# A change to a kernel

A Trainium2 kernel in raw Bass. Each change is traced through the code before it is run; then its result is given, and at the end why.

## The inputs

The reference program's inputs, by name, type and shape:

~~~text
L0_attn_a_x: float32 [8, 512, 256]
L0_attn_a_Wq: float32 [256, 1024]
L0_attn_a_Wk: float32 [256, 2048]
L0_attn_a_Wv: float32 [256, 2048]
L0_attn_a_Wb: float32 [256, 16]
L0_attn_a_Wa: float32 [256, 8]
L0_attn_a_A_log: float32 [8]
L0_attn_a_dt_bias: float32 [8]
L0_attn_a_conv_q_w: float32 [1024, 1, 4]
L0_attn_a_conv_k_w: float32 [2048, 1, 4]
L0_attn_a_conv_v_w: float32 [2048, 1, 4]
L0_attn_a_Wg: float32 [256, 1024]
L0_attn_a_norm_w: float32 [128]
L0_attn_a_Wo: float32 [1024, 256]
L0_attn_b_Wq: float32 [256, 2048]
L0_attn_b_Wk: float32 [256, 512]
L0_attn_b_Wv: float32 [256, 512]
L0_attn_b_Wg: float32 [2048, 4]
L0_attn_b_Wd: float32 [512, 4]
L0_attn_b_Wo: float32 [2048, 256]
L0_ffn_W1: float32 [512, 256]
L0_ffn_b1: float32 [512]
L0_ffn_W2: float32 [512, 512]
L0_ffn_b2: float32 [512]
L0_ffn_W3: float32 [256, 512]
L0_ffn_b3: float32 [256]
~~~

## The kernel

This version passes the check below. Parts that the changes do not touch are left out, as marked.

~~~python
from contextlib import ExitStack
import numpy as np
import concourse.bass as bass
from concourse import mybir
ACT = mybir.ActivationFunctionType
ALU = mybir.AluOpType
F32 = mybir.dt.float32
F32R = mybir.dt.float32r
AX_X = mybir.AxisListType.X
P = 128
B, L, D = 8, 512, 256
KD = D // P
TT = L // P
H = 8
NJ = 2
C = 64
NC = L // C
CONV = 4
NAB = H * NJ + H
# ... lines 20 to 25 left out
LEVELS = (4, 5, 6)
SM = 1 << LEVELS[0]
NSM = NC * P // SM
CONSTS = {}
_at = 0
# ... lines 31 to 37 stand in the diff
def constants():
    m = np.zeros((P, NCONST), np.float32)
    def put(name, a):
        lo, hi = CONSTS[name]
        m[:a.shape[0], lo:hi] = a
    r, t = np.arange(P), np.arange(C)
    put("ident", np.eye(P))
    put("ones", np.ones((P, P)))
    twice = lambda a: np.tile(a, (2, 1))
    put("le_rep", twice(t[:, None] <= r[None, :] // NJ))
    put("gt_rep", twice(t[:, None] > r[None, :] // NJ))
    put("pick0", 2 * t[:, None] == r[None, :])
    put("pick1", 2 * t[:, None] + 1 == r[None, :])
    put("le", twice(t[:, None] <= t[None, :]))
# ... lines 52 to 63 stand in the diff
    tile = np.arange(TT)
    tails = (tile[:, None] > tile[None, :TT - 1]).astype(np.float32)
    put("tails", np.tile(tails.reshape(1, -1), (P, 1)))
    put("tail_count", np.tile((L - P * (tile + 1))[None, :], (P, 1)))
    put("pick_group", np.repeat(np.eye(HKV), P, axis=1))
    return m
class Chain:
    def __init__(self, eng, sem):
        self.eng, self.sem, self.n, self.base = eng, sem, 0, 0
    def link(self, ins):
        self.n += 1
        ins.then_inc(self.sem, 1)
        self.eng.wait_ge(self.sem, self.base + self.n)
    def mark(self, ins):
        self.n += 1
        ins.then_inc(self.sem, 1)
# ... lines 80 to 82 left out
def build_tables(nc, io, sems):
    BH = B * H
    with ExitStack() as ctx:
        def sb(name, shape, dtype=F32):
            return ctx.enter_context(nc.sbuf_tensor(name, shape, dtype))
        def ps(name, shape):
            return ctx.enter_context(nc.psum_tensor(name, shape, F32))
        const = sb("t_const", [P, NCONST])
        cc = {k: const[:, lo:hi] for k, (lo, hi) in CONSTS.items()}
# ... lines 92 to 110 left out
        tab = sb("t_tab", [P, BH, 5, NC])
# ... lines 112 to 183 left out
                            mm = nc.tensor.transpose(ps_x[:, k, m * P:(m + 1) * P], xn[:, m, k * P:(k + 1) * P], cc["ident"])
# ... lines 185 to 239 left out
        def _(dve):
# ... lines 241 to 245 left out
            with dve.Fori(0, B // 2) as pair:
                for par in (0, 1):
# ... lines 248 to 259 left out
                    for m in range(TT):
                        ins = V.tensor_scalar(xn[:, m, :], x[par][:, m, :], mv[:, m, 0:1], rstd[:, m:m + 1], ALU.subtract, ALU.mult)
# ... lines 262 to 297 left out
def delta_rule(nc, io, sems):
    with ExitStack() as ctx:
        def sb(name, shape, dtype=F32):
            return ctx.enter_context(nc.sbuf_tensor(name, shape, dtype))
        def ps(name, shape):
            return ctx.enter_context(nc.psum_tensor(name, shape, F32))
        def some(n, name, shape, dtype=F32):
            return [sb(f"{name}{i}", shape, dtype) for i in range(n)]
        HC = NC // 2
        QN = 4
        const = sb("g_const", [P, NCONST])
        cc = {k: const[:, lo:hi] for k, (lo, hi) in CONSTS.items()}
        levels = cc["levels"].rearrange("p (l n) -> p l n", l=len(LEVELS))
# ... lines 311 to 315 left out
        tab = some(2, "g_tab", [P, 5, NC])
        ctab = some(QN, "g_ctab", [P, 2, NC])
        conv = some(2, "g_conv", [P, L])
        kT = some(QN, "g_kT", [P, L, NJ])
        vT = sb("g_vT", [P, L, NJ])
        qT = sb("g_qT", [P, L])
        sq = sb("g_sq", [P, NC, P])
        sqq = sb("g_sqq", [P, TT, P])
        ss, rk2, rk, bk2, bk = (sb(f"g_{n}", [P, NC]) for n in ("ss", "rk2", "rk", "bk2", "bk"))
        ssq = sb("g_ssq", [P, TT])
        qden = some(QN, "g_qden", [P, TT])
        kend = some(QN, "g_kend", [P, NC, P])
# ... lines 328 to 335 stand in the diff
        rep = sb("g_rep", [P, 3, P], F32R)
        gsum = sb("g_gsum", [P, 2, NC, C], F32R)
# ... lines 338 to 340 left out
        S = some(2, "g_S", [P, P])
# ... lines 342 to 347 left out
        small = sb("g_small", [NSM, SM, SM])
        prod = sb("g_prod", [NSM, SM, SM])
# ... lines 350 to 356 stand in the diff
        s = sems
# ... lines 358 to 377 stand in the diff
        pairs = lambda t: t.rearrange("p (i e) n -> p i e n", e=2)
        def chunks_of(name):
            ap = io[name]
            return bass.AP(tensor=ap.tensor, offset=ap.offset, ap=[[P, P], [P * P + P, NC], [1, P]])
        def blocks_of(name):
# ... lines 383 to 390 stand in the diff
        def units(eng, turn):
            with eng.Fori(0, B // 2) as i:
# ... lines 393 to 398 left out
        def _(sp):
            sp.dma_start(const[:], io["consts"]).then_inc(s["d_const"], 16)
            sp.dma_start(norm_w[:], io["norm_w"]).then_inc(s["d_const"], 16)
            def store(u):
                sp.wait_ge(s["d_oT"], u + 1)
                sp.dma_start(io["oT_d"][bass.ds(u, 1)].rearrange("a p l -> p (a l)"), oT[:]).then_inc(s["d_store"], 16)
            def rows(b):
                for i, piece in enumerate((x_hi, x_lo)):
                    sp.dma_start(piece[:].rearrange("p k l -> p (k l)").bitcast(F32),
                                 io["xs_d"][bass.ds(b, 1), i:i + 1].rearrange("a i p n -> p (a i n)")).then_inc(s["d_x"], 16)
            def tables(u, par):
                sp.dma_start(tab[par][:].rearrange("p k c -> p (k c)"), io["tab_d"][:, bass.ds(u, 1), :].rearrange("p a k -> p (a k)")).then_inc(s[f"d_tab{par}"], 16)
# ... lines 411 to 414 left out
            def turn(u, q, pair, b, hp):
                par = q % 2
                store(u)
                sp.wait_ge(s["d_bv"], 2 * u + 2)
# ... lines 419 to 421 left out
                sp.wait_ge(s["d_L"], 2 * u + 4)
                sp.dma_start(chunks_of("lower_d"), Lm[par][:]).then_inc(s["d_Ls"], 16)
                sp.wait_ge(s["d_Ls"], 16 * u + 16)
                sp.dma_start(small[:], blocks_of("lower_d")).then_inc(s["d_D"], 16)
                if hp * QN + q == H - 1:
                    sp.wait_ge(s["d_proj"], NB * u + NB + 1)
                    rows(b + 1)
                sp.wait_ge(s["d_X"], u + 1)
                for i, name in enumerate(("low_d", "upp_d")):
# ... lines 431 to 439 stand in the diff
            tap_rows(0, 0)
            tables(0, 0)
            rows(0)
# ... lines 443 to 445 left out
            for name in ("low_d", "upp_d"):
                ap = io[name]
                zeros = bv[0][:].rearrange("p c n -> p (c n)")
                sp.dma_start(bass.AP(tensor=ap.tensor, offset=ap.offset, ap=[[NC * P, P], [1, NC * P]]), zeros).then_inc(s["d_blank"], 16)
                sp.dma_start(bass.AP(tensor=ap.tensor, offset=ap.offset + NC * P * P, ap=[[NC, P], [1, NC]]), zeros[:, 0:NC]).then_inc(s["d_blank"], 16)
# ... lines 451 to 460 left out
        def _(pe):
            M = nc.tensor
            ident = cc["ident"]
            def project(u, par, n, pieces=(0, 1)):
                terms = [(a[par], c, k) for k in range(KD) for a, c in ((w_hi, x_hi), (w_hi, x_lo), (w_lo, x_hi))]
                for i, (a, c, k) in enumerate(terms):
                    if k not in pieces:
                        continue
# ... lines 469 to 513 stand in the diff
            def spread_read(u):
                M.matmul(dmt_b[:], rep[:, 2, :], gsum[:, 0], start=True, stop=True).then_inc(s["d_dm"], 1)
            def spread_start(u):
                pe.wait_ge(s["d_exp"], 3 * u + 1)
                M.matmul(gam_b[:], rep[:, 0, :], gsum[:, 0], start=True, stop=True).then_inc(s["d_dm"], 1)
            def chain_ks(u, q, c):
                pe.wait_ge(s["d_S"], (NC - 1) * u + c)
                keys = kT[(q + 2) % QN][:].rearrange("p (c t) j -> p c (t j)", c=NC)
                M.matmul(chn[:, 0, :], keys[:, c, :], S[c % 2][:], start=True, stop=True).then_inc(s["d_ks"], 1)
# ... lines 523 to 529 stand in the diff
            def chain_s(u, q, c, made, ready=None):
                if c == 0:
                    pe.wait_ge(s["d_kend"], 2 * made - 1)
                    pe.wait_ge(s["d_qg"], made)
                    pe.wait_ge(s["d_at"], made)
                    pe.wait_ge(s["d_on"], u + 1)
                pe.wait_ge(s["d_us"], NC * u + c + 1)
                if c < NC - 1:
                    M.matmul(chn[:, 2, :], kend[(q + 2) % QN][:, c, :], us[:], start=True, stop=True).then_inc(s["d_ds"], 1)
# ... lines 539 to 545 stand in the diff
                    mm.then_inc(s["d_o"], 1)
            def turn(u, q, pair, b, hp, own=True, inverse=True):
                par = q % 2
# ... lines 549 to 558 stand in the diff
                    for c in range(hf * HC, (hf + 1) * HC):
                        mm = M.matmul(dst[:, c, :], keys(kT[q])[:, c, :], qT[:, c * C:(c + 1) * C], start=True, stop=True)
# ... lines 561 to 564 left out
                chain_u(u, par, 0)
                if own:
                    pe.wait_ge(s["d_bv"], 2 * u + 1)
                    project(u, par, V0, (0,))
                chain_s(u, q, 0, made)
# ... lines 570 to 572 left out
                if own:
                    pe.wait_ge(s["d_bv"], 2 * u + 2)
# ... lines 575 to 605 left out
                chain_u(u, par, 4)
                if own:
                    pe.wait_ge(s["d_silu"], 5 * u + 6)
                    pe.wait_ge(s["d_kend"], 2 * u + 3)
                    pe.wait_ge(s["d_ksq"], 2 * u + 1)
                    read_out(0)
                chain_s(u, q, 4, made)
                if own:
                    read_out(1).then_inc(s["d_kq"], 1)
                if inverse:
# ... lines 616 to 693 stand in the diff
                mm.then_inc(s["d_ot"], 1)
            pe.wait_ge(s["d_const"], 32)
# ... lines 696 to 699 left out
            spread_start(0)
# ... lines 701 to 707 left out
            turn(UNITS + 1, 1, None, None, None, own=False, inverse=False)
        @block.scalar
        def _(act):
            A = nc.scalar.activation
            def silu(u, q, n):
                act.wait_ge(s["d_conv"], 5 * u + TURN[n] + 2)
                dst = {K0: kT[q][:, :, 0], K1: kT[q][:, :, 1], V0: vT[:, :, 0], V1: vT[:, :, 1], QB: qT[:]}[n]
                if n == K0:
                    act.wait_ge(s["d_o"], u + 1)
                A(dst, conv[TURN[n] % 2][:], ACT.Silu).then_inc(s["d_silu"], 1)
            def first_tap(u, par, n):
                act.wait_ge(s["d_silu"], 5 * u + TURN[n] + 1)
                act.wait_ge(s["d_proj"], NB * u + 1 + TURN[n] + 1)
                A(conv[TURN[n] % 2][:], BANK[n][:], ACT.Copy, scale=taps[par][:, n, CONV - 1:CONV]).then_inc(s["d_tap"], 1)
# ... lines 722 to 733 stand in the diff
            def decay_read(u, par):
                act.wait_ge(s["d_dm"], 3 * u + 2)
                A(dmt[par][:].rearrange("p c n -> p (c n)"), dmt_b[:], ACT.Exp).then_inc(s["d_exp"], 1)
            def decay_start(u, par):
                act.wait_ge(s["d_dm"], 3 * u + 3)
                A(gam[par][:], gam_b[:], ACT.Exp).then_inc(s["d_exp"], 1)
            def squares(u, hf):
                act.wait_ge(s["d_ktr"], 2 * u + 1 + hf)
                for c in range(hf * HC, (hf + 1) * HC):
                    ins = A(sq[:, c, :], by_chunk(ktr_b[hf])[:, c - hf * HC, :], ACT.Square, accum_out=ss[:, c:c + 1])
                ins.then_inc(s["d_ksq"], 1)
            def turn(u, q, pair=None, b=None, hp=None, own=True, inverse=True):
# ... lines 746 to 765 left out
                if own:
                    act.wait_ge(s["d_proj"], NB * u + 1 + NB)
                    act.wait_ge(s["d_oT"], u + 1)
                    A(gate[q][:], BANK[GB][:], ACT.Silu).then_inc(s["d_gate"], 1)
                copy_u(u, 5)
                if own:
# ... lines 772 to 781 stand in the diff
                    decay_start(u + 1, 1 - par)
                copy_u(u, 7)
                if own:
                    act.wait_ge(s["d_rk2"], u + 1)
                    A(rk[:], rk2[:], ACT.Sqrt).then_inc(s["d_rk"], 1)
# ... lines 787 to 794 stand in the diff
                    act.wait_ge(s["d_qtr"], u + 1)
                    for m in range(TT):
                        ins = A(sqq[:, m, :], by_chunk(qtr_b)[:, m, :], ACT.Square, accum_out=ssq[:, m:m + 1])
                    ins.then_inc(s["d_qsq"], 1)
                    act.wait_ge(s[f"d_w{1 - par}"], 16 * (pair + par) + 16)
                    first_tap(u + 1, 1 - par, K0)
                    A(tiny[:], tiny[:], ACT.Silu)
            act.wait_ge(s["d_wr"], 16)
            A(w_hi[0][:], w_raw[:], ACT.Copy).then_inc(s["d_whi"], 1)
# ... lines 804 to 813 left out
        def _(dve):
# ... lines 815 to 818 left out
            def convolve(u, par, n, first, last):
                y, x = conv[TURN[n] % 2], BANK[n]
                for k in range(first, last):
# ... lines 822 to 824 left out
                    else:
                        dve.wait_ge(ch.sem, ch.base + conv_link[0])
                    ins = V.scalar_tensor_tensor(out=y[:, k:L], in0=x[:, 0:L - k], scalar=tap, in1=y[:, k:L], op0=ALU.mult, op1=ALU.add)
                    if k < CONV - 1:
                        conv_link[0] = ch.mark(ins)
# ... lines 830 to 857 stand in the diff
                                       op0=ALU.mult, op1=ALU.add).then_inc(s["d_R"], 1)
            def chain_S(u, q, c):
                dve.wait_ge(s["d_ds"], (NC - 1) * u + c + 1)
                if c == 0:
                    ins = V.tensor_copy(S[1][:], chn[:, 2, :])
                else:
                    ins = V.scalar_tensor_tensor(out=S[(c + 1) % 2][:], in0=S[c % 2][:], scalar=ctab[(q + 2) % QN][:, 1, c:c + 1], in1=chn[:, 2, :],
                                                 op0=ALU.mult, op1=ALU.add)
                ins.then_inc(s["d_S"], 1)
            def lower(u, par, hf):
# ... lines 868 to 875 stand in the diff
            def turn(u, q, pair=None, b=None, hp=None, own=True, inverse=True, base=None):
                ch.turn(u * PER + PRE if base is None else base)
# ... lines 878 to 917 left out
                    convolve(u, par, V1, 1, 2)
                chain_R(u, q, 5)
# ... lines 920 to 969 stand in the diff
                                       op0=ALU.mult, op1=ALU.mult).then_inc(s["d_oT"], 1)
                if own:
                    dve.wait_ge(s["d_qsq"], u + 2)
                    V.tensor_scalar(qden[q][:], ssq[:], NORM_GUARD, P * LN_EPS, ALU.max, ALU.mult)
                if own and PER != ch.n:
                    raise ValueError(f"links of one turn: {ch.n}")
            for t in (oT, *kT, *kend, *bv, *U):
                V.memset(t[:], 0.0)
# ... lines 978 to 983 stand in the diff
            convolve(0, 0, K0, 1, 2)
            units(dve, turn)
            turn(UNITS, 0, own=False)
            turn(UNITS + 1, 1, own=False, inverse=False, base=UNITS * PER + PRE + LAST)
        @block.gpsimd
        def _(pool):
            G = nc.gpsimd
            ch = Chain(pool, s["d_sub"])
            STEPS = 2 * (SM - 2) + 2
            def sums(u, pair, par):
                pool.wait_ge(s[f"d_tab{par}"], 16 * pair + 16)
                g = tab[par][:, 4, :].unsqueeze(2).to_broadcast([P, NC, C])
                G.tensor_tensor(gsum[:, 0], g, cc["le"].unsqueeze(1).to_broadcast([P, NC, C]), ALU.mult)
                G.tensor_tensor(gsum[:, 1], g, cc["gt"].unsqueeze(1).to_broadcast([P, NC, C]), ALU.mult).then_inc(s["d_gm"], 1)
# ... lines 998 to 1005 left out
            def substitute(u):
# ... lines 1007 to 1014 left out
                ch.link(G.tensor_tensor(prod[:], small[:], block_of("below"), ALU.mult))
                G.tensor_tensor(inv[:, 0], prod[:], block_of("unit"), ALU.add)
                G.tensor_tensor(inv[:, 1], prod[:].rearrange("p i j -> p j i"), block_of("unit"), ALU.add).then_inc(s["d_X"], 1)
            def turn(u, q, pair, b, hp):
# ... lines 1019 to 1022 left out
                G.tensor_tensor(dmt[par][:], dmt[par][:], cc["reach"].unsqueeze(1).to_broadcast([P, NC, C]), ALU.mult).then_inc(s["d_dp"], 1)
# ... lines 1024 to 1027 left out
                G.tensor_tensor(dm[:], dm[:], bc(bk2[:]), ALU.mult).then_inc(s["d_dp"], 1)
# ... lines 1029 to 1035 left out
                G.tensor_tensor(own_half(qg[par]), span(qT), span(gam[par]), ALU.mult).then_inc(s["d_qg"], 1)
# ... lines 1037 to 1051 left out
            sums(0, 0, 0)
            units(pool, turn)
# ... lines 1054 to 1060 stand in the diff
        def sb(name, shape, dtype=F32):
            return ctx.enter_context(nc.sbuf_tensor(f"{p}_{name}", shape, dtype))
        def ps(name, shape):
            return ctx.enter_context(nc.psum_tensor(f"{p}_{name}", shape, F32))
# ... lines 1065 to 1067 left out
        ident = sb("ident", [P, P])
# ... lines 1069 to 1089 left out
        rows = lambda ap: ap.rearrange("a (m p) d -> p (a m) d", p=P)
# ... lines 1091 to 1104 left out
        def _(sp):
            def load(b, par):
                sp.dma_start(x[par][:], rows(io[src][bass.ds(b, 1)])).then_inc(s[f"x{par}"], 16)
# ... lines 1108 to 1148 left out
        def _(pe):
            M = nc.tensor
# ... lines 1151 to 1215 left out
        def _(act):
            A = nc.scalar.activation
# ... lines 1218 to 1235 left out
            def second(b, n):
# ... lines 1237 to 1286 left out
        def _(dve):
# ... lines 1288 to 1291 left out
            def norm(b, par):
# ... lines 1293 to 1302 left out
                for m in range(TT):
                    ins = V.bn_aggr(mv[:, m, :], stats[:, m, :])
# ... lines 1305 to 1328 left out
            def turn(b, par, first, more):
                second = lambda n: low(b, n, h2_hi, h2_lo, "h2_hi", "h2_lo")
# ... lines 1331 to 1388 left out
def attention(nc, io, sems, src, dst):
    with ExitStack() as ctx:
        def sb(name, shape, dtype=F32):
            return ctx.enter_context(nc.sbuf_tensor(f"a_{name}", shape, dtype))
        def ps(name, shape):
            return ctx.enter_context(nc.psum_tensor(f"a_{name}", shape, F32))
# ... lines 1395 to 1398 left out
        cc = {k: const[:, lo:hi] for k, (lo, hi) in CONSTS.items()}
        ident = cc["ident"]
# ... lines 1401 to 1423 left out
        one, ones = sb("one", [P, P]), sb("ones", [P, P], F32R)
# ... lines 1425 to 1434 left out
        first = [0, L, 2 * L - P, 3 * L - 3 * P]
# ... lines 1436 to 1447 left out
        def _(sp):
            rows = lambda ap: ap.rearrange("a (m p) d -> p (a m) d", p=P)
# ... lines 1450 to 1508 left out
        def _(pe):
            M = nc.tensor
# ... lines 1511 to 1556 left out
            def turn_probs(t, g, fresh=False):
# ... lines 1558 to 1562 left out
                for k in range(TT):
                    bank, at = place[k]
# ... lines 1565 to 1568 left out
            def values(t, n, g, bp, fresh=False):
                j = G * t + g
                pe.wait_ge(s["pta"], 2 * j + 2)
                pe.wait_ge(s["ptv"], j + 1)
                if not fresh:
                    pe.wait_ge(s["oT"], j)
                at = slice(n * P, (n + 1) * P)
                for k in range(TT):
                    mm = M.matmul(out[:, k * P:L], v[bp][:, k, at], pt[g % 2][:, first[k]:first[k] + L - k * P], start=(k == 0), stop=(k == TT - 1))
                mm.then_inc(s["pv"], 1)
# ... lines 1579 to 1845 left out
                V.tensor_tensor(q_lo[g % 2][:], pa[:], q_hi[g % 2][:], ALU.subtract).then_inc(s["qT"], 1)
            def key(t, tp_):
                dve.wait_ge(s["k_hi"], t + 1)
                V.tensor_tensor(k_lo[tp_][:], pa[:], k_hi[tp_][:], ALU.subtract).then_inc(s["kT"], 1)
# ... lines 1850 to 1952 left out
            V.tensor_copy(ones[:], one[:]).then_inc(s["one"], 1)
# ... lines 1954 to 1997 left out
                Gp.tensor_tensor(dg[:], cc["ident"].unsqueeze(1).to_broadcast([P, TAIL, P]), fl[:].unsqueeze(2).to_broadcast([P, TAIL, P]),
                                 ALU.mult).then_inc(s["dg"], 1)
# ... lines 2000 to 2079 left out
~~~

## The check

Each version is built for the chip and then run in the instruction-level simulator with its race detector on. The run must end, and the outputs must be finite and agree with the reference within bounds. A version can fail by a data race, a semaphore race, a deadlock, NaN or inf, wrong values, a read of memory that it has not written, or a refusal by the build. The simulator fills memory that was never written with NaN and refuses most reads of bytes that still belong to an earlier tile.

## Change 1, to the kernel above

~~~diff
--- before.py
+++ after.py
@@ -31,7 +31,7 @@
 for _name, _width in (("ident", P), ("ones", P), ("le_rep", P), ("gt_rep", P), ("pick0", P), ("pick1", P),
                       ("le", C), ("gt", C), ("reach", C), ("levels", len(LEVELS) * C), ("causal", P),
                       ("tails", TT * (TT - 1)), ("tail_count", TT), ("pick_group", HKV * P),
-                      ("below", SM * SM), ("unit", SM * SM)):
+                      ("below", SM * SM), ("unit", SM * SM), ("first", SM)):
     CONSTS[_name] = (_at, _at + _width)
     _at += _width
 NCONST = _at
@@ -52,12 +52,13 @@
     put("gt", twice(t[:, None] > t[None, :]))
     put("reach", r[:, None] // NJ <= t[None, :])
     lev = np.zeros((P, len(LEVELS), C), np.float32)
-    lev[0:C, -1, :] = -1.0
+    lev[:, -1, :] = -1.0
     for i, l in enumerate(LEVELS[:-1]):
         s = 1 << l
         for at in range(0, P, 2 * s):
             lev[at:at + s, i, 0:s] = -1.0
     put("levels", lev.reshape(P, len(LEVELS) * C))
+    put("first", r[:, None] % (2 * SM) == np.arange(SM)[None, :])
     put("below", np.tile(-np.tril(np.ones((SM, SM)), -1).reshape(1, -1), (P, 1)))
     put("unit", np.tile(np.eye(SM).reshape(1, -1), (P, 1)))
     put("causal", np.where(r[None, :] <= r[:, None], 3.0e38, NEG))
@@ -328,8 +329,10 @@
         bv = some(2, "g_bv", [P, NC, P])
         U = some(2, "g_U", [P, NC, P])
         T = sb("g_T", [P, NC, P])
+        T2 = sb("g_T2", [P, HC, C])
         Lm = some(2, "g_L", [P, NC, P])
-        nu = sb("g_nu", [P, NC, C])
+        nu0, nu1 = sb("g_nu0", [P, NC, 2 * SM]), sb("g_nu1", [P, NC, 2 * SM])
+        nu2 = sb("g_nu2", [P, HC, C])
         dm = sb("g_dm", [P, NC, C])
         dmt = some(2, "g_dmt", [P, NC, C])
         gam = some(2, "g_gam", [P, L])
@@ -350,7 +353,7 @@
         inv = sb("g_inv", [NSM, 2, SM, SM])
         scrap = sb("g_scrap", [P, 32])
         tiny = sb("g_tiny", [P, 1])
-        lev = [ps(f"g_lev{i}", [P, HC, P]) for i in (0, 1)]
+        lev = ps("g_lev", [P, 2, HC, P])
         r = [ps(f"g_r{i}", [P, L]) for i in range(4)]
         chn = ps("g_chn", [P, TT, P])
         ob = ps("g_ob", [P, TT, P])
@@ -358,20 +361,18 @@
         UNITS = B * H
         BANK = {K0: r[0], K1: r[1], V0: r[2], QB: r[3], V1: r[2], GB: r[3]}
         TURN = {K0: 0, K1: 1, V0: 2, QB: 3, V1: 4, GB: 5}
-        ktr_b, vtr_b, gram_b = (r[0], r[1]), (r[2], r[3]), lev
+        ktr_b, vtr_b = (r[0], r[1]), (r[2], r[3])
         kq_b, qtr_b = r[0], r[1]
         dm_b, dmt_b, gam_b = r[3], r[2], r[3]
         def by_chunk(bank, n=P):
             return bank[:].rearrange("p (c n) -> p c n", n=n)
         def half(m, hf):
             return m[:, hf * HC:(hf + 1) * HC, :]
-        def blk(m, l, second):
-            size = 1 << l
-            return m.rearrange("p c (n k) -> p c n k", k=2 * size)[:, :, :, second * size:(second + 1) * size]
-        QUADS = (slice(0, C), slice(C, P))
-        BLOCKS = {l: [slice(i, i + (2 << l)) for i in range(0, P, 2 << l)] for l in LEVELS[:-1]}
-        def packed(m, l):
-            return m.rearrange("p c (n k) -> p c n k", k=1 << l)
+        def parity(m):
+            return m[:].rearrange("p (c e) n -> p e c n", e=2)
+        QUAD = [slice(i, i + 2 * SM) for i in range(0, P, 2 * SM)]
+        def home(i, c):
+            return i ^ 2 if c % 2 else i
         def own_half(m):
             ap = m[:, :, 0:C]
             return bass.AP(tensor=ap.tensor, offset=ap.offset, ap=[list(ap.ap[0]), [2 * P, NC // 2], [P + C, 2], [1, C]])
@@ -383,8 +384,6 @@
             ap = io[name]
             return bass.AP(tensor=ap.tensor, offset=ap.offset, ap=[[SM * P + SM, NSM], [P, SM], [1, SM]])
         NLV = len(LEVELS)
-        NL2 = 2 * NLV
-        NT2 = 2 * (NLV - 1)
         START = {"d_proj": 1, "d_conv": 1, "d_silu": 2, "d_gate": 2, "d_store": 1, "d_kend": 2, "d_qg": 1, "d_at": 1, "d_on": 1,
                  "d_oT": 1, "d_U": 1, "d_L": 2, "d_bv": 2, "d_qsq": 1, "d_o": 2, "d_TU": 1, "d_zero": 1}
         block = ctx.enter_context(nc.Block())
@@ -431,9 +430,12 @@
                     sp.dma_start(blocks_of(name), inv[:, i]).then_inc(s["d_XT"], 16)
                 sp.wait_ge(s["d_wlo"], u + 2)
                 weights(hp * QN + q + 2)
-                sp.wait_ge(s["d_un"], NL2 * u + NL2)
+                sp.wait_ge(s["d_un"], NLV * u + NLV - 1)
                 sp.wait_ge(s["d_XT"], 32 * u + 32)
-                sp.dma_start(T[:], chunks_of("low_d")).then_inc(s["d_TU"], 16)
+                rows_T = chunks_of("low_d").rearrange("p (c e) n -> p e c n", e=2)
+                sp.dma_start(parity(T)[:, 0], rows_T[:, 0]).then_inc(s["d_TU"], 16)
+                for to, of in ((slice(0, C), slice(C, P)), (slice(C, P), slice(0, C))):
+                    sp.dma_start(parity(T)[to, 1], rows_T[of, 1]).then_inc(s["d_TU"], 16)
                 sp.wait_ge(s["d_u"], NC * u + NC)
                 sp.dma_start(U[par][:], chunks_of("upp_d")).then_inc(s["d_TU"], 16)
             weights(0)
@@ -469,45 +471,69 @@
                     mm = M.matmul(BANK[n][:], a[:, k, n, :], c[:, k, :], start=(i == 0), stop=(i == len(terms) - 1))
                 if KD - 1 in pieces:
                     mm.then_inc(s["d_proj"], 1)
-            def transposes(bank, src, n, sem, ready=None):
+            def transposes(bank, src, n, sem):
                 dst = by_chunk(bank)
                 for c in range(n):
-                    if ready and c == n - 1:
-                        ready()
                     mm = M.transpose(dst[:, c, :], src(c), ident)
                 mm.then_inc(sem, 1)
-            def lev_nu(u, o, li, hf, own):
-                l = LEVELS[li]
-                for c in range(HC):
-                    if li == NLV - 1:
-                        mm = M.matmul(lev[hf][0:C, c, C:P], Lm[o][C:P, hf * HC + c, 0:C], U[o][C:P, hf * HC + c, C:P], start=True, stop=True)
-                        continue
-                    for r in BLOCKS[l]:
-                        mm = M.matmul(lev[hf][r, c, 0:1 << l], Lm[o][r, hf * HC + c, r], U[o][r, hf * HC + c, r.start + (1 << l):r.stop], start=True, stop=True)
+            def have_inverse(u, own):
+                pe.wait_ge(s["d_TU"], 64 * u + 1)
+                if own:
+                    pe.wait_ge(s["d_L"], 2 * u + 4)
+            def have_mask(u, li):
+                pe.wait_ge(s["d_nus"], NLV * u + li + 1)
+            def have_copy(u, li):
+                pe.wait_ge(s["d_Tc"], 2 * u + li + 1)
+            def have_U(u, li):
+                pe.wait_ge(s["d_U"], NLV * u + li + 2)
+            def nu_small(u, o):
+                for p in range(HC):
+                    for c in (2 * p, 2 * p + 1):
+                        for i, at_ in enumerate(QUAD):
+                            mm = M.matmul(lev[QUAD[home(i, c)], c % 2, p, 0:SM], Lm[o][at_, c, at_], U[o][at_, c, at_.start + SM:at_.stop], start=True, stop=True)
                 mm.then_inc(s["d_nu"], 1)
-            def have_inverse(u, own):
-                pe.wait_ge(s["d_TU"], 32 * u + 1)
-                if own:
-                    pe.wait_ge(s["d_L"], 2 * u + 4)
-            def have_copy(u, li, hf):
-                pe.wait_ge(s["d_Tc"], NT2 * u + 2 * (li - 1) + hf + 1)
-            def have_mask(u, li, hf):
-                pe.wait_ge(s["d_nus"], NL2 * u + 2 * li + hf + 1)
-            def lev_un(u, li, hf):
-                for c in range(HC):
-                    if li == NLV - 1:
-                        mm = M.matmul(lev[hf][0:C, c, 0:C], T[0:C, hf * HC + c, 0:C], nu[0:C, hf * HC + c, :], start=True, stop=True)
-                        continue
-                    l = LEVELS[li]
-                    for r in BLOCKS[l]:
-                        mm = M.matmul(lev[hf][r, c, 0:1 << l], T[r, hf * HC + c, r], nu[r, hf * HC + c, 0:1 << l], start=True, stop=True)
+            def un_small(u):
+                for p in range(HC):
+                    for c in (2 * p, 2 * p + 1):
+                        for i, at_ in enumerate(QUAD):
+                            h = QUAD[home(i, c)]
+                            M.matmul(lev[at_, c % 2, p, SM:2 * SM], T[h, c, at_], nu0[h, c, SM:2 * SM], start=True, stop=True)
+                for p in range(HC):
+                    for c in (2 * p, 2 * p + 1):
+                        for i in (0, 2):
+                            h = QUAD[home(i, c)]
+                            first = T[h, c, QUAD[i].start:QUAD[i].start + SM]
+                            mm = M.matmul(lev[h, 0, p, (2 + c % 2) * SM:(3 + c % 2) * SM], nu0[h, c, :], first, start=True, stop=True)
                 mm.then_inc(s["d_un"], 1)
-            def lev_T(u, o, li, hf):
-                pe.wait_ge(s["d_U"], NL2 * u + 1 + 2 * li + hf + 1)
-                for c in range(HC):
-                    rows = C if li == NLV - 2 and c else P
-                    mm = M.transpose(lev[hf][0:rows, c, 0:rows], U[o][0:rows, hf * HC + c, 0:rows], ident[0:rows, 0:rows])
+            def nu_mid(u, o):
+                for p in range(HC):
+                    for c in (2 * p, 2 * p + 1):
+                        for i in (0, 2):
+                            a, d = QUAD[i], QUAD[i + 1]
+                            mm = M.matmul(lev[QUAD[home(i, c)], c % 2, p, 4 * SM:6 * SM], Lm[o][d, c, a], U[o][d, c, d], start=True, stop=True)
+                mm.then_inc(s["d_nu"], 1)
+            def un_mid(u):
+                for p in range(HC):
+                    for c in (2 * p, 2 * p + 1):
+                        for i in (0, 2):
+                            a, h = QUAD[i], QUAD[home(i, c)]
+                            mm = M.matmul(lev[a, c % 2, p, 6 * SM:8 * SM], T[h, c, a], nu1[h, c, :], start=True, stop=True)
+                mm.then_inc(s["d_un"], 1)
+            def turn_T(u, o):
+                for p in range(HC):
+                    mm = M.transpose(lev[:, 0, p, 0:C], U[o][0:C, 2 * p:2 * p + 2, 0:C], ident[0:C, 0:C])
                 mm.then_inc(s["d_T"], 1)
+            def nu_last(u, o):
+                for p in range(HC):
+                    for e in (0, 1):
+                        mm = M.matmul(lev[e * C:(e + 1) * C, 1, p, C:P], Lm[o][C:P, 2 * p + e, 0:C], U[o][C:P, 2 * p + e, C:P], start=True, stop=True)
+                mm.then_inc(s["d_nu"], 1)
+            def un_last(u):
+                for p in range(HC):
+                    for e in (0, 1):
+                        h = slice(e * C, (e + 1) * C)
+                        mm = M.matmul(lev[0:C, e, p, 0:C], T2[h, p, :], nu2[h, p, :], start=True, stop=True)
+                mm.then_inc(s["d_un"], 1)
             def spread_end(u):
                 pe.wait_ge(s["d_gm"], u + 1)
                 M.matmul(dm_b[:], rep[:, 1, :], gsum[:, 1], start=True, stop=True).then_inc(s["d_dm"], 1)
@@ -523,7 +549,7 @@
             def chain_u(u, par, c):
                 if c == 0:
                     pe.wait_ge(s["d_oT"], u + 1)
-                    pe.wait_ge(s["d_U"], NL2 * u + 1)
+                    pe.wait_ge(s["d_U"], NLV * u + 1)
                 else:
                     pe.wait_ge(s["d_R"], (NC - 1) * u + c)
                 M.matmul(chn[:, 1, :], U[par][:, c, :], bv[par][:, 0, :] if c == 0 else R[:], start=True, stop=True).then_inc(s["d_u"], 1)
@@ -539,7 +565,7 @@
                 dst = ob[:, c // 2, :]
                 mm = M.matmul(dst, at[(q + 2) % QN][:, c, :], us[:], start=(c % 2 == 0), stop=False)
                 if ready:
-                    have_mask(u, *ready)
+                    have_mask(u, ready)
                 if c:
                     mm = M.matmul(dst, qg[q % 2][:, c, :], S[c % 2][:], start=False, stop=(c % 2 == 1))
                 if c == NC - 1:
@@ -549,10 +575,10 @@
                 o = 1 - par
                 made = u + 1 if inverse else u
                 keys = lambda x: x[:].rearrange("p (c t) j -> p c (t j)", c=NC)
-                def gram(hf):
-                    for c in range(HC):
-                        k = keys(kT[q])[:, hf * HC + c, :]
-                        mm = M.matmul(gram_b[hf][:, c, :], k, k, start=True, stop=True)
+                def gram(e):
+                    for p in range(HC):
+                        k = keys(kT[q])[:, 2 * p + e, :]
+                        mm = M.matmul(lev[:, e, p, :], k, k, start=True, stop=True)
                     mm.then_inc(s["d_gram"], 1)
                 def read_out(hf):
                     dst = by_chunk(kq_b, C)
@@ -616,78 +642,60 @@
                     have_inverse(u, own)
                 chain_ks(u, q, 5)
                 if inverse:
-                    lev_nu(u, o, 0, 0, own)
+                    nu_small(u, o)
                 chain_u(u, par, 5)
-                if inverse:
-                    lev_nu(u, o, 0, 1, own)
                 if own:
                     pe.wait_ge(s["d_gate"], u + 3)
                     spread_end(u + 1)
-                chain_s(u, q, 5, made, (0, 0) if inverse else None)
+                chain_s(u, q, 5, made, 0 if inverse else None)
                 if inverse:
-                    lev_un(u, 0, 0)
-                    have_mask(u, 0, 1)
+                    un_small(u)
                 chain_ks(u, q, 6)
-                if inverse:
-                    lev_un(u, 0, 1)
-                chain_u(u, par, 6)
                 if own:
                     pe.wait_ge(s["d_conv"], 5 * u + 6)
                     spread_read(u + 1)
                 if inverse:
-                    lev_T(u, o, 0, 0)
+                    have_U(u, 0)
+                    have_copy(u, 0)
+                chain_u(u, par, 6)
+                if inverse:
+                    nu_mid(u, o)
                 chain_s(u, q, 6, made)
+                if own:
+                    spread_start(u + 1)
                 if inverse:
-                    lev_T(u, o, 0, 1)
-                if own:
-                    have_copy(u, 1, 0)
-                    spread_start(u + 1)
-                elif inverse:
-                    have_copy(u, 1, 0)
-                if inverse:
-                    lev_nu(u, o, 1, 0, own)
-                    have_copy(u, 1, 1)
+                    have_mask(u, 1)
                 chain_ks(u, q, 7)
                 if inverse:
-                    lev_nu(u, o, 1, 1, own)
-                    have_mask(u, 1, 0)
+                    un_mid(u)
                 chain_u(u, par, 7)
-                if inverse:
-                    lev_un(u, 1, 0)
-                chain_s(u, q, 7, made, (1, 1) if inverse else None)
-                if inverse:
-                    lev_un(u, 1, 1)
                 if own:
                     pe.wait_ge(s["d_silu"], 5 * u + 7)
                     pe.wait_ge(s["d_exp"], 3 * u + 6)
                     transposes(vtr_b[0], lambda c: keys(vT)[:, c, :], HC, s["d_vtr"])
+                chain_s(u, q, 7, made)
+                if own:
+                    transposes(vtr_b[1], lambda c: keys(vT)[:, HC + c, :], HC, s["d_vtr"])
                 if inverse:
-                    lev_T(u, o, 1, 0)
-                    lev_T(u, o, 1, 1)
-                if own:
-                    transposes(vtr_b[1], lambda c: keys(vT)[:, HC + c, :], HC, s["d_vtr"])
+                    have_U(u, 1)
+                    turn_T(u, o)
+                    nu_last(u, o)
+                if own:
                     pe.wait_ge(s["d_kend"], 2 * u + 4)
                     pe.wait_ge(s["d_ksq"], 2 * u + 2)
-                    transposes(qtr_b, lambda m: qT[:, m * P:(m + 1) * P], TT, s["d_qtr"], lambda: have_copy(u, 2, 1))
-                elif inverse:
-                    have_copy(u, 2, 1)
-                if inverse:
-                    lev_nu(u, o, 2, 0, own)
-                    lev_nu(u, o, 2, 1, own)
-                if own:
+                    transposes(qtr_b, lambda m: qT[:, m * P:(m + 1) * P], TT, s["d_qtr"])
                     if hp * QN + q == H - 1:
                         pe.wait_ge(s["d_x"], 32 * b + 64)
                     pe.wait_ge(s["d_wlo"], u + 2)
                     pe.wait_ge(s["d_at"], u + 2)
                     project(u + 1, 1 - par, K0, (0,))
-                    if inverse:
-                        have_mask(u, 2, 1)
+                if inverse:
+                    have_copy(u, 1)
+                    have_mask(u, 2)
+                if own:
                     project(u + 1, 1 - par, K0, (1,))
-                elif inverse:
-                    have_mask(u, 2, 1)
                 if inverse:
-                    lev_un(u, 2, 0)
-                    lev_un(u, 2, 1)
+                    un_last(u)
                 pe.wait_ge(s["d_on"], u + 2)
                 for m in range(TT):
                     mm = M.transpose(chn[:, m, :], on[:, m, :], ident)
@@ -722,12 +730,16 @@
             def copy_u(u, c):
                 act.wait_ge(s["d_u"], NC * u + c + 1)
                 A(us[:], chn[:, 1, :], ACT.Copy).then_inc(s["d_us"], 1)
-            def copy_T(u, li, hf):
-                act.wait_ge(s["d_T"], NT2 * u + 2 * li + hf + 1)
-                if li == NLV - 2:
-                    A(half(T, hf)[0:C, :, 0:C], lev[hf][0:C, :, 0:C], ACT.Copy).then_inc(s["d_Tc"], 1)
-                else:
-                    A(blk(half(T, hf), LEVELS[li], 0), blk(lev[hf][:], LEVELS[li], 0), ACT.Copy).then_inc(s["d_Tc"], 1)
+            def copy_small(u):
+                act.wait_ge(s["d_U0"], u + 1)
+                for q in (0, 2):
+                    ap = T[QUAD[q], :, QUAD[q].start:QUAD[q].start + SM]
+                    dst = bass.AP(tensor=ap.tensor, offset=ap.offset, ap=[list(ap.ap[0]), [2 * P, HC], [P + (C if q == 0 else -C), 2], [1, SM]])
+                    ins = A(dst, lev[QUAD[q], 0, :, 2 * SM:4 * SM].rearrange("p c (e n) -> p c e n", e=2), ACT.Copy)
+                ins.then_inc(s["d_Tc"], 1)
+            def copy_turned(u):
+                act.wait_ge(s["d_T"], u + 1)
+                A(T2[:], lev[:, 0, :, 0:C], ACT.Copy).then_inc(s["d_Tc"], 1)
             def decay_end(u):
                 act.wait_ge(s["d_dm"], 3 * u + 1)
                 A(dm[:].rearrange("p c n -> p (c n)"), dm_b[:], ACT.Exp).then_inc(s["d_exp"], 1)
@@ -772,10 +784,9 @@
                     silu(u, q, V1)
                     act.wait_ge(s["d_L"], 2 * u + 4)
                     decay_end(u + 1)
+                if inverse:
+                    copy_small(u)
                 copy_u(u, 6)
-                if inverse:
-                    copy_T(u, 0, 0)
-                    copy_T(u, 0, 1)
                 if own:
                     decay_read(u + 1, 1 - par)
                     act.wait_ge(s["d_qg"], u + 1)
@@ -787,8 +798,7 @@
                 act.wait_ge(s["d_o"], u + 3)
                 A(osq[:], ob[:], ACT.Square).then_inc(s["d_osq"], 1)
                 if inverse:
-                    copy_T(u, 1, 0)
-                    copy_T(u, 1, 1)
+                    copy_turned(u)
                 act.wait_ge(s["d_oden"], u + 1)
                 A(osd[:], oden[:], ACT.Sqrt).then_inc(s["d_osd"], 1)
                 if own:
@@ -830,28 +840,33 @@
                     else:
                         ins.then_inc(s["d_conv"], 1)
             conv_link = [0]
-            def lev_mask(u, li, hf):
-                l = LEVELS[li]
-                dve.wait_ge(s["d_nu"], NL2 * u + 2 * li + hf + 1)
-                if li < NLV - 1:
-                    n = 1 << l
-                    V.tensor_tensor(half(nu, hf)[:, :, 0:n], lev[hf][:, :, 0:n], levels[:, li, 0:n].unsqueeze(1).to_broadcast([P, HC, n]),
-                                    ALU.mult).then_inc(s["d_nus"], 1)
-                    return
-                mask = packed(levels[:, li, :].unsqueeze(1).to_broadcast([P, HC, C]), l)
-                V.tensor_tensor(packed(half(nu, hf), l), blk(lev[hf][:], l, 1), mask, ALU.mult).then_inc(s["d_nus"], 1)
-            def lev_add(u, o, li, hf):
-                l = LEVELS[li]
-                dst = blk(half(U[o], hf), l, 1)
-                dve.wait_ge(s["d_un"], NL2 * u + 2 * li + hf + 1)
-                if li < NLV - 1:
-                    for r in BLOCKS[l]:
-                        to = half(U[o], hf)[r, :, r.start + (1 << l):r.stop]
-                        ins = V.tensor_tensor(to, to, lev[hf][r, :, 0:1 << l], ALU.add)
-                    ins.then_inc(s["d_U"], 1)
-                    return
-                rows = C if li == NLV - 1 else P
-                V.tensor_tensor(dst[0:rows], dst[0:rows], packed(lev[hf][:, :, 0:C], l)[0:rows], ALU.add).then_inc(s["d_U"], 1)
+            def mask_small(u):
+                dve.wait_ge(s["d_nu"], NLV * u + 1)
+                V.tensor_tensor(parity(nu0)[:, :, :, SM:2 * SM], lev[:, :, :, 0:SM], levels[:, 0, 0:SM].unsqueeze(1).unsqueeze(1).to_broadcast([P, 2, HC, SM]),
+                                ALU.mult).then_inc(s["d_nus"], 1)
+            def mask_mid(u):
+                dve.wait_ge(s["d_nu"], NLV * u + 2)
+                V.tensor_tensor(parity(nu1), lev[:, :, :, 4 * SM:6 * SM], levels[:, 1, 0:2 * SM].unsqueeze(1).unsqueeze(1).to_broadcast([P, 2, HC, 2 * SM]),
+                                ALU.mult).then_inc(s["d_nus"], 1)
+            def mask_last(u):
+                dve.wait_ge(s["d_nu"], NLV * u + 3)
+                V.tensor_tensor(nu2[:], lev[:, 1, :, C:P], levels[:, 2, :].unsqueeze(1).to_broadcast([P, HC, C]), ALU.mult).then_inc(s["d_nus"], 1)
+            def add_small(u, o, quads, sem):
+                dve.wait_ge(s["d_un"], NLV * u + 1)
+                for i in quads:
+                    to = parity(U[o])[QUAD[i], :, :, QUAD[i].start + SM:QUAD[i].stop]
+                    ins = V.tensor_tensor(to, to, lev[QUAD[i], :, :, SM:2 * SM], ALU.add)
+                ins.then_inc(s[sem], 1)
+            def add_mid(u, o):
+                dve.wait_ge(s["d_un"], NLV * u + 2)
+                for i in (0, 2):
+                    to = parity(U[o])[QUAD[i], :, :, QUAD[i + 1]]
+                    ins = V.tensor_tensor(to, to, lev[QUAD[i], :, :, 6 * SM:8 * SM], ALU.add)
+                ins.then_inc(s["d_U"], 1)
+            def add_last(u, o):
+                dve.wait_ge(s["d_un"], NLV * u + 3)
+                to = parity(U[o])[0:C, :, :, C:P]
+                V.tensor_tensor(to, to, lev[0:C, :, :, 0:C], ALU.add).then_inc(s["d_U"], 1)
             def chain_R(u, q, c):
                 dve.wait_ge(s["d_ks"], (NC - 1) * u + c)
                 V.scalar_tensor_tensor(out=R[:], in0=chn[:, 0, :], scalar=ctab[(q + 2) % QN][:, 0, c:c + 1], in1=bv[q % 2][:, c, :],
@@ -868,8 +883,8 @@
                 if hf == 0:
                     dve.wait_ge(s["d_dp"], 2 * u + 2)
                 dve.wait_ge(s["d_gram"], 2 * u + 1 + hf)
-                V.tensor_tensor(half(Lm[par], hf).rearrange("p c (t j) -> p c t j", j=NJ), gram_b[hf][:].rearrange("p c (t j) -> p c t j", j=NJ),
-                                half(dm, hf).unsqueeze(3).to_broadcast([P, HC, C, NJ]), ALU.mult).then_inc(s["d_L"], 1)
+                V.tensor_tensor(parity(Lm[par])[:, hf].rearrange("p c (t j) -> p c t j", j=NJ), lev[:, hf].rearrange("p c (t j) -> p c t j", j=NJ),
+                                parity(dm)[:, hf].unsqueeze(3).to_broadcast([P, HC, C, NJ]), ALU.mult).then_inc(s["d_L"], 1)
             def end_keys(u, q, hf):
                 V.tensor_tensor(half(kend[q], hf), by_chunk(ktr_b[hf]), tab[q % 2][:, 3, hf * HC:(hf + 1) * HC].unsqueeze(2).to_broadcast([P, HC, P]),
                                 ALU.mult).then_inc(s["d_kend"], 1)
@@ -920,50 +935,49 @@
                 if own:
                     convolve(u, par, V1, 2, 3)
                 if inverse:
-                    lev_mask(u, 0, 0)
+                    mask_small(u)
                 if own:
                     convolve(u, par, V1, 3, 4)
                 chain_S(u, q, 5)
                 if inverse:
-                    lev_mask(u, 0, 1)
+                    add_small(u, o, (0, 2), "d_U0")
                 chain_R(u, q, 6)
                 if inverse:
-                    lev_add(u, o, 0, 0)
-                    lev_add(u, o, 0, 1)
+                    add_small(u, o, (1, 3), "d_U")
                 if own:
                     dve.wait_ge(s["d_kq"], u + 1)
                     dve.wait_ge(s["d_dp"], 2 * u + 1)
                     V.tensor_tensor(own_half(at[q]), pairs(by_chunk(kq_b, C)), pairs(dmt[par][:]), ALU.mult).then_inc(s["d_at"], 1)
+                if inverse:
+                    mask_mid(u)
                 chain_S(u, q, 6)
-                if inverse:
-                    lev_mask(u, 1, 0)
                 chain_R(u, q, 7)
                 if inverse:
-                    lev_mask(u, 1, 1)
-                    lev_add(u, o, 1, 0)
-                    lev_add(u, o, 1, 1)
+                    add_mid(u, o)
+                if own:
+                    dve.wait_ge(s["d_rk"], u + 1)
+                    ch.link(V.tensor_tensor(bk[:], rk[:], tab[par][:, 0, :], ALU.mult))
+                def values(hf):
+                    dve.wait_ge(s["d_vtr"], 2 * u + 1 + hf)
+                    V.tensor_tensor(half(bv[par], hf), by_chunk(vtr_b[hf]), bk[:, hf * HC:(hf + 1) * HC].unsqueeze(2).to_broadcast([P, HC, P]),
+                                    ALU.mult).then_inc(s["d_bv"], 1)
+                if own:
+                    values(0)
                 dve.wait_ge(s["d_osq"], u + 1)
                 ch.link(V.tensor_reduce(oss[:], osq[:], AX_X, ALU.add))
                 V.scalar_tensor_tensor(out=oden[:], in0=oss[:], scalar=1.0 / P, in1=qden[(q + 2) % QN][:], op0=ALU.mult, op1=ALU.add).then_inc(s["d_oden"], 1)
                 if own:
-                    dve.wait_ge(s["d_rk"], u + 1)
-                    ch.link(V.tensor_tensor(bk[:], rk[:], tab[par][:, 0, :], ALU.mult))
-                    for hf in (0, 1):
-                        dve.wait_ge(s["d_vtr"], 2 * u + 1 + hf)
-                        V.tensor_tensor(half(bv[par], hf), by_chunk(vtr_b[hf]), bk[:, hf * HC:(hf + 1) * HC].unsqueeze(2).to_broadcast([P, HC, P]),
-                                        ALU.mult).then_inc(s["d_bv"], 1)
+                    values(1)
+                if inverse:
+                    mask_last(u)
                 dve.wait_ge(s["d_osd"], u + 1)
                 ch.link(V.reciprocal(orec[:], osd[:]))
                 V.tensor_tensor(on[:], ob[:], orec[:].unsqueeze(2).to_broadcast([P, TT, P]), ALU.mult).then_inc(s["d_on"], 1)
-                if inverse:
-                    lev_mask(u, 2, 0)
-                    lev_mask(u, 2, 1)
                 if own:
                     dve.wait_ge(s[f"d_w{1 - par}"], 16 * (pair + par) + 16)
                     convolve(u + 1, 1 - par, K0, 1, 2)
                 if inverse:
-                    lev_add(u, o, 2, 0)
-                    lev_add(u, o, 2, 1)
+                    add_last(u, o)
                 dve.wait_ge(s["d_ot"], u + 1)
                 dve.wait_ge(s["d_store"], 16 * u + 17)
                 V.scalar_tensor_tensor(out=oT[:], in0=chn[:].rearrange("p m n -> p (m n)"), scalar=norm_w[:], in1=gate[(q + 2) % QN][:],
@@ -978,6 +992,7 @@
             V.memset(scrap[:, 31:32], 0.0).then_inc(s["d_zero2"], 1)
             dve.wait_ge(s["d_zero"], 1)
             dve.wait_ge(s["d_const"], 32)
+            V.tensor_copy(nu0[:, :, 0:SM], cc["first"].unsqueeze(1).to_broadcast([P, NC, SM]))
             V.tensor_copy(rep[:], const[:, CONSTS["ones"][0]:CONSTS["gt_rep"][1]].rearrange("p (n k) -> p n k", n=3)).then_inc(s["d_rep"], 1)
             ch.turn(0)
             dve.wait_ge(s["d_w0"], 16)
@@ -1054,7 +1069,7 @@
 D_SEMS = ["d_const", "d_zero", "d_zero2", "d_x", "d_w0", "d_w1", "d_wr", "d_whi", "d_wlo", "d_tab0", "d_tab1", "d_store", "d_blank", "d_Ls", "d_D", "d_X", "d_XT", "d_TU", "d_sub",
           "d_proj", "d_tap", "d_rep", "d_gm", "d_dm", "d_exp", "d_conv", "d_silu", "d_gate", "d_ktr", "d_ksq", "d_rk2", "d_rk",
           "d_qtr", "d_qsq", "d_vtr", "d_bv", "d_kq", "d_at", "d_gram", "d_L", "d_dp",
-          "d_kend", "d_qg", "d_nu", "d_nus", "d_un", "d_U", "d_T", "d_Tc",
+          "d_kend", "d_qg", "d_nu", "d_nus", "d_un", "d_U", "d_U0", "d_T", "d_Tc",
           "d_ks", "d_R", "d_u", "d_us", "d_ds", "d_S", "d_o", "d_osq", "d_oden", "d_osd", "d_on", "d_ot", "d_oT", "d_dve"]
 def feed_forward(nc, io, sems, p, src, dst, delta_out):
     with ExitStack() as ctx:
~~~

### Trace

1. Hunks in order.
 - Constants: adds "first"; `lev[:, -1, :]` now covers all rows.
 - Buffers: adds T2 and nu0/nu1/nu2, drops nu. `lev` becomes one PSUM tensor [P, 2, HC, P].
 - Helpers: `parity`, `QUAD`, `home` replace `blk`, `packed`, `BLOCKS`.
 - SP: waits d_un at `NLV * u + NLV - 1`; T is loaded by three DMAs, U by one (d_TU).
 - PE helpers: nu/un for small, mid and last, plus `turn_T`; semaphores d_nu, d_un, d_T.
 - `chain_u` and `chain_s` waits; gram by parity; PE turn reordered.
 - ACT: `copy_small` and `copy_turned` (d_Tc, new d_U0).
 - DVE: mask_*, add_*, `lower` by parity, turn reordered, nu0 head filled from "first".
 - Semaphore list: d_U0.

2. PSUM space. Per partition `lev` is 2 x 4 x 128 x 4 = 4096 bytes, two banks; each `lev[:, e]` is exactly one. With four r banks, chn and ob the total is eight, as before. Each matmul output stays inside one bank.

3. Do PE row tiles collide in one bank x quadrant? In `nu_small`, even c writes bank 0, quadrant i from row tile i. Odd c writes bank 1, quadrant i^2 from row tile i. In `un_small`, odd c writes quadrant i from row tile i^2, the same pairing; its second loop writes bank 0, quadrant h from row tile h. `nu_mid` uses row tile i+1 into quadrant home(i,c), but `have_U(u, 0)` precedes it and d_U follows d_un, so `un_small` has ended. `un_last` puts row 0 in bank 0 and row 64 in bank 1. These pairs are consistent with the Trainium skill's PSUM page on different row tiles.

4. Semaphore counts per unit. d_nu, d_nus, d_un and d_U rise 3 each: small, mid, last. d_U starts at 1, so `have_U(u, 0)` = 3u+2 is met by `add_small(..., "d_U")`, and `have_U(u, 1)` = 3u+3 by `add_mid`. `chain_u` at c=0 waits 3u+1, met by the previous unit's `add_last`. d_Tc rises 2: `have_copy(u, 0)` = 2u+1, `have_copy(u, 1)` = 2u+2. d_TU rises 4 x 16 = 64 from 1, matching `64 * u + 1`. d_T rises once and `copy_turned` waits u+1. These agree.

5. Layout of T. SP loads even chunks straight and odd chunks with the 64-row halves swapped. For c=1, i=0, h is rows 64..95, and T[h, 1, 0:32] holds original rows 0..31, which is what `un_small` needs. `copy_small` for q=0 steps P+64 for the odd chunk, so rows 0..31 get columns 64..79, chunk quadrant 2. For q=2 it steps P-64, columns 0..15. Its source `(2 + c % 2) * SM` matches "e n". SP overwrites T only after d_un = 3u+2, the increment of `un_mid`, T's last reader.

6. Reads of bytes not freshly written. `mask_mid` reads all quadrants of `lev[:, :, :, 4 * SM:6 * SM]`, yet `nu_mid` writes only quadrants 0 and 2. In a turn with `own` the others still hold gram products, which covered every column of the bank, and `levels` is zero there for level 1 (rows 32..63 and 96..127). The products are finite zeros. nu0 columns 0:16 come from the `tensor_copy` of "first" before the turns, ahead of `mask_small` in DVE order. That source row pattern gives ones at r % 32 < 16, the identity head wanted.

7. The handshake around `un_small`. It reads `nu0[h, c, SM:2 * SM]`, which only `mask_small` writes, with `.then_inc(s["d_nus"], 1)`. Which PE wait precedes that read? The turn has no `have_mask(u, 0)` of its own. The sequence is `nu_small`, `chain_u(u, par, 5)`, `spread_end`, `chain_s(u, q, 5, made, 0 if inverse else None)`, `un_small(u)`. The wait is therefore expected inside `chain_s`:
 `if ready:` / `have_mask(u, ready)`.
 The argument used to be the tuple (0, 0), which is true. Now it is the integer 0, which is false in Python. With u=0, inverse=True, ready=0, the branch is skipped and no wait on d_nus >= 1 is emitted. The same happens for every u; no other call passes a level.

8. Could another wait cover it? Between `nu_small` and `un_small` PE waits on:
 - d_R for c=5, raised by `chain_R(u, q, 5)`, which stands before `mask_small` in DVE's order;
 - d_gate u+3, from ACT after d_proj and d_oT;
 - d_gm, from GpSimd;
 - d_us 8u+6, from ACT's `copy_u`, which needs only d_u.
 None follows `mask_small` of unit u. The first PE wait that DVE can meet only after the mask is d_S for c=6 in `chain_ks(u, q, 6)`, issued after `un_small`; `chain_S(u, q, 5)` comes later in DVE than the mask. So nothing orders the pair.

9. Consequences. DVE's `mask_small` waits for `d_nu`, may run a slice of `convolve` before it, and writes nu0 while PE may already read it. `mask_small` also reads both lev banks over all partitions while `un_small` writes those same banks at columns 16:32 and beyond. The PSUM page calls a TensorE write beside a VectorE read in one bank x quadrant a collision. In unit 0, a PE that gets ahead would also read never-written nu0 columns; in later units, stale ones. That symptom depends on timing, while the missing order does not.

10. Remaining places. `turn_T` writes bank 0 and `nu_last` bank 1, so ACT's `copy_turned` and PE's `nu_last` touch different banks. `mask_last` reads bank 1 only. `un_last` waits for both copy and mask. `add_small` splits its signal: `copy_small` waits d_U0 and reads bank 0 in quadrants 0 and 2 while DVE adds in 1 and 3, different quadrants, which may overlap. PE's `nu_mid` waits for both d_U and d_Tc. The three-dimensional input of `turn_T`, 64 x (2 x 64) to 128 x 64, has matching sizes; whether the builder accepts the form is not shown.

11. Weighing. The reorganised counts, banks and layouts hold, but `if ready:` with ready = 0 removes the only ordering between `mask_small` and `un_small`, on nu0 and on the lev banks, on every schedule. The forecast is that the race detector reports it in the first unit. An unwritten read of nu0 is the second possibility, and a build refusal of the transpose form a distant third.

Verdict before the run: it fails with a data race (chance of passing: 4 in 100).

### Result

The version was refused by the build.

~~~text
AssertionError: matmul: the stationary operand (lhsT) lowers to [[1024, 64], [128, 2], [1, 64]], which must be a [K, M] pattern with exactly one free dimension (got 3 dims including the partition dim); slice or rearrange lhsT so its free dims merge (the compiler back end: "RHS AP can only have one free dimension")
  line 714, in _: units(pe, turn)
  line 396, in units: turn(b * H + hp * QN + q, q, b * (H // 2) + hp * (QN // 2) + q // 2, b, hp)
  line 681, in turn: turn_T(u, o)
  line 524, in turn_T: mm = M.transpose(lev[:, 0, p, 0:C], U[o][0:C, 2 * p:2 * p + 2, 0:C], ident[0:C, 0:C])
~~~

## Trying a fix

The message rejects the `transpose` in `turn_T` because its input, `U[o][0:C, 2 * p:2 * p + 2, 0:C]`, becomes the stationary operand. One partition of U is NC * P = 1024 elements, hence [1024, 64]. The two chunks give [128, 2], and C columns give [1, 64]. Chunks step by 128 but only 64 columns are taken, so the free dims cannot merge. The change's new `turn_T` line brought this in; step 10 left it open. A repair must give one chunk per transpose, with chunk e landing in partitions e * C to (e + 1) * C, where `copy_turned` and `un_last` expect it. Both start in row tile 0. The refusal also hid step 7's fault: `if ready:` drops level 0, so `un_small` needs the test against None. No other printed stationary operand has two free dims.

~~~diff
--- before.py
+++ after.py
@@ -522,5 +522,6 @@
             def turn_T(u, o):
                 for p in range(HC):
-                    mm = M.transpose(lev[:, 0, p, 0:C], U[o][0:C, 2 * p:2 * p + 2, 0:C], ident[0:C, 0:C])
+                    for e in (0, 1):
+                        mm = M.transpose(lev[e * C:(e + 1) * C, 0, p, 0:C], U[o][0:C, 2 * p + e, 0:C], ident[0:C, 0:C])
                 mm.then_inc(s["d_T"], 1)
             def nu_last(u, o):
@@ -565,5 +566,5 @@
                 dst = ob[:, c // 2, :]
                 mm = M.matmul(dst, at[(q + 2) % QN][:, c, :], us[:], start=(c % 2 == 0), stop=False)
-                if ready:
+                if ready is not None:
                     have_mask(u, ready)
                 if c:
~~~

Each transpose now has a 64 x 64 input with one free dim, and the pair fills the same 128 x 64 area. `d_T` still rises once, on the last of eight. Waiting for `d_nus` in `chain_s` cannot deadlock: `nu_small` and the `d_ds` matmul come earlier. New risks are a builder objection to output partition 64 from input partition 0, and a fault hidden in left-out lines, such as initial contents of T or another wait on `d_TU`. Chance of passing: 77 in 100.

The patched version was refused by the build.

~~~text
DOES NOT COMPILE: (Matmult: I-1939)Source Kernel "kernel:"File "kernel.py",line 525 [INTERNAL_ERROR] [NCC_IBIR151] PSUM partition on transpose matrix multiplication outputs must be 0, got partition 64 instead!
[cut]
~~~

### A second try, on top of the first

The first fault is gone: the stationary pattern now lowers, and a rule that it hid shows in the backend. Line 525 is the patched `M.transpose` in `turn_T`, and the patch itself fell short. A float32 transpose must put its output at PSUM partition 0, but for e = 1 the slice `lev[e * C:(e + 1) * C, 0, p, 0:C]` starts at partition 64. The rest of the message is cut. The odd chunk still has to land there, since `un_last` pairs T2 rows 64 to 127 with the same rows of nu2. An ordinary matmul supplies this: with the U chunk stationary and `ident[0:C, 0:C]` moving, lhsT.T @ rhs is the transposed chunk. `nu_last` already writes ordinary matmul outputs at partition 64. No other printed transpose starts its output off partition 0.

~~~diff
--- before.py
+++ after.py
@@ -523,5 +523,5 @@
                 for p in range(HC):
                     for e in (0, 1):
-                        mm = M.transpose(lev[e * C:(e + 1) * C, 0, p, 0:C], U[o][0:C, 2 * p + e, 0:C], ident[0:C, 0:C])
+                        mm = M.matmul(lev[e * C:(e + 1) * C, 0, p, 0:C], U[o][0:C, 2 * p + e, 0:C], ident[0:C, 0:C], start=True, stop=True)
                 mm.then_inc(s["d_T"], 1)
             def nu_last(u, o):
~~~

The refused form is gone, and every output is still 64 x 64 inside bank 0, from row tile 0, with `d_T` raised once on the last. Each product sums one value times 1 with finite zeros, so values should hold within the bounds. `start=True` disturbs nothing, as no group is open in that bank. What remains is risk in parts never yet run: a race or wrong values in the new layout, or a left-out line on T or `d_TU`. Chance of passing: 80 in 100.

The patched version passed the check.

The pass confirms that the build accepts one ordinary matmul per chunk and that outputs and ordering hold in the simulator; nothing ran on a chip. For the check the patch cures the refusal. It gives up the two-chunk transpose: `turn_T` now issues eight matmuls for four transposes. The first try said that a repair "must give one chunk per transpose"; that is too strong, since the odd chunk cannot be turned by a transpose into partition 64, and the form that passed is a matmul. The `if ready is not None:` hunk was never run alone, so the pass does not prove that it was needed.

## Why change 1 failed

The deciding rule is the build's, as its first message states it: a stationary operand has exactly one free dimension. The second message states another rule, which change 1 kept and the first try broke: here, in float32, a transpose puts its output at PSUM partition 0. The tensor engine page of the Trainium skill gives the arithmetic, `lhsT.T @ rhs`, by which a matmul against the identity also turns a chunk.

Before the change `lev_T` transposed one chunk at a time into `lev[hf][0:rows, c, 0:rows]`, which kept both rules. The level went to `chain_s` as a tuple, which is true even for level 0. An optional level has to be tested against None, since 0 is a level too.

The refusal comes while the kernel is built, before any simulation.

On a chip. The build refuses this version, so no program exists and nothing reaches a chip.

The trace in hindsight. Step 10 reached the line and let it go: the input "has matching sizes; whether the builder accepts the form is not shown". It compared element counts and did not write out the steps of the slice. A split by chunk alone, kept as a transpose into partition 64, breaks the second rule, as the first try showed.

Step 11 called a build refusal "a distant third" behind a race, although the build comes before the race detector. Its forecast and the verdict of a data race were therefore wrong for the version as run.

Steps 7 and 8 describe a real second fault by the code: ready = 0 makes `if ready:` false, and no wait orders `mask_small` before `un_small`. The patched version mends it. The race itself was not run, because change 1 was refused by the build.

Step 6 says "finite zeros" loosely: the leftover products are finite, and the zero mask makes them zero.

To carry over. When a change feeds TensorE a multi-chunk slice as lhsT or as the input of a transpose, write out its [step, count] pairs and check that the free dims merge into one, since matching element counts do not show it. Check too that each float32 transpose's output starts at PSUM partition 0; where it cannot, use a matmul against the identity. When a level passed as a tuple becomes an integer, check each truth test against level 0.
